# A change to a kernel

A Trainium2 kernel in raw Bass for eight cores. Each change is traced through the code before it is run; then its result is given, and at the end why.

## The inputs

From the reference program:

~~~python
kernel_name = 'mk_seq_preln_d1_jaxref_1024_43f8e2'
~~~

The reference program's inputs, by name, type and shape, before any split over the cores:

~~~text
L0_attn_x: float32 [8, 2048, 1024]
L0_attn_Wq: float32 [8, 16, 1024, 64]
L0_attn_bq: float32 [8, 16, 64]
L0_attn_Wk: float32 [8, 16, 1024, 64]
L0_attn_bk: float32 [8, 16, 64]
L0_attn_Wv: float32 [8, 16, 1024, 64]
L0_attn_bv: float32 [8, 16, 64]
L0_attn_Wo: float32 [8, 1024, 1024]
L0_attn_bo: float32 [8, 1024]
L0_attn_ln1_s: float32 [8, 1024]
L0_attn_ln1_b: float32 [8, 1024]
L0_attn_W1: float32 [8, 1024, 4096]
L0_attn_b1: float32 [8, 4096]
L0_attn_W2: float32 [8, 4096, 1024]
L0_attn_b2: float32 [8, 1024]
L0_attn_ln2_s: float32 [8, 1024]
L0_attn_ln2_b: float32 [8, 1024]
L0_ffn_norm_g: float32 [1024]
L0_ffn_norm_b: float32 [1024]
L0_ffn_slot_g: float32 [1024]
L0_ffn_slot_b: float32 [1024]
L0_ffn_scale: float32 [1]
L0_ffn_slot_embeds: float32 [16, 64, 1024]
L0_ffn_Wg: float32 [16, 1024, 2048]
L0_ffn_bg: float32 [16, 2048]
L0_ffn_Wu: float32 [16, 1024, 2048]
L0_ffn_bu: float32 [16, 2048]
L0_ffn_Wd: float32 [16, 2048, 1024]
L0_ffn_bd: float32 [16, 1024]
~~~

## The kernel

This version passes the check below. Parts that the changes do not touch are left out, as marked.

~~~python
import numpy as np
import concourse.bass as bass
import concourse.mybir as mybir
from concourse.bass_utils import run_bass_kernel_spmd
from contextlib import ExitStack
F32 = mybir.dt.float32
BF16 = mybir.dt.bfloat16
AF = mybir.ActivationFunctionType
ALU = mybir.AluOpType
AX = mybir.AxisListType
P, D, S = 128, 1024, 2048
DC, FC, NSUB = 8, 32, 8
NT, T = 4, 512
NEXP, SLOT, ES = 16, 64, 1024
# ... lines 15 to 18 left out
EBLK = 384
ESLOT = 8
BCOLS = 104
# ... lines 22 to 24 left out
C_EPST, C_EPSS, C_EPS2 = 88, 89, 90
C_SG, C_SB = 91, 99
C_MX, C_NM, C_SM, C_S1, C_RS = 0, 8, 16, 24, 26
C_MXB, C_NMB, C_SMB, C_S1B, C_RSB = 32, 40, 44, 52, 56
FC_NG, FC_NB, FC_SG, FC_SB, FC_SCALE, FC_M1, FC_M2 = 0, 8, 16, 24, 32, 40, 41
H_Z, H_E0, H_R0, H_E1, H_R1 = 12288, 14336, 14848, 15360, 15872
H_QF = (8192, 10240, 6144)
HB_EO, HB_DT, HB_SE, HB_XT, HB_EW = 0, 4096, 8192, 16384, 16384
# ... lines 33 to 41 left out
        for kind in "kvq":
# ... lines 43 to 52 left out
UNITS = [x for i in range(NSUB) for x in layer_units(i)]
AT = {x: u for u, x in enumerate(UNITS)}
NU = len(UNITS)
LAYER = NU // NSUB
UBANK, UBEFORE, AFTER_KVQ = [], [], {}
_in = {}
for _u, _x in enumerate(UNITS):
    _k = _u % LAYER
# ... lines 61 to 67 left out
for _x in UNITS:
    _kind = "o" if _x[0] == "d" else _x[0]
# ... lines 70 to 73 left out
        for j, kind in ((1, "k"), (2, "v"), (0, "q")):
# ... lines 75 to 81 left out
        for tiles in (((2,), (3,)) if i == NSUB - 1 and g == 1 else (both,)):
# ... lines 83 to 85 left out
BLOCKS = [x for i in range(NSUB) for x in layer_blocks(i)]
BLOCK = {x[0]: b for b, x in enumerate(BLOCKS)}
DRAM = [i * NBLK + x[1] for i in range(NSUB) for x in layer_blocks(i)]
DONE = [max(AT[y] for y in x[2]) for x in BLOCKS]
LAST = 2 * NSUB
END_TILES = [(LAST, 0), (LAST, 1), (LAST + 1, 0), (LAST + 1, 1), (LAST, 2), (LAST + 1, 2), (LAST, 3), (LAST + 1, 3)]
END_PAIRS = [(LAST, t, p) for p in range(4) for t in (0, 1)]
END_PAIRS += [(LAST + 1, t, p) for t in (0, 1) for p in range(4)]
END_PAIRS += [(LAST, 2, p) for p in range(4)] + [(LAST, 3, 0), (LAST, 3, 1)]
END_PAIRS += [(LAST + 1, 2, p) for p in range(4)] + [(LAST, 3, 2), (LAST, 3, 3)]
# ... lines 96 to 120 stand in the diff
    return FC if u < NU and UNITS[u][0] == "d" else DC
def later(u, count):
    while count > 0:
        u += 1
        count -= matmuls(u)
    return u
# ... lines 127 to 147 stand in the diff
        _list.sort(key=lambda x: pair_no(*x))
S0 = next(u for u in ROWS if ROWS[u] == (LAST, 0))
S2 = AT[("d", NSUB - 1, 0, 2)]
S3 = AT[("d", NSUB - 1, 0, 3)]
GROUPS = ((0, 1, 2, 3), (4, 5, 6), (7,))
YS = [("y", n, c, t) for n in range(2) for t in range(NT) for c in range(DC)]
# ... lines 154 to 194 left out
    for kind in "ts":
# ... lines 196 to 209 left out
PARTS = list(expert_units())
# ... lines 211 to 217 left out
for _x in PARTS:
    _kind = _x[0]
# ... lines 220 to 223 left out
    elif _kind == "b":
        BANK[_x] = 2 * (_x[1] % 2) + _x[2]
    elif _kind == "y":
        BANK[_x] = _turn % 4
        _turn += 1
    else:
        BANK[_x] = {"g": 4, "u": 5, "t": 6 + _x[-1], "s": 6 + _x[-1], "r": 6 + _x[-1], "c": 6 + _x[1] % 2,
# ... lines 231 to 236 stand in the diff
    ximg = nc.dram_tensor("ximg", [P, DC * S], F32, kind="ExternalInput").ap()
    wblk = nc.dram_tensor("wblk", [NSUB * NBLK, P, 1024], F32, kind="ExternalInput").ap()
    bblob = nc.dram_tensor("bblob", [P, NSUB * BCOLS], F32, kind="ExternalInput").ap()
    ident = nc.dram_tensor("ident", [P, P], F32, kind="ExternalInput").ap()
    seimg = nc.dram_tensor("seimg", [P, DC * ES], F32, kind="ExternalInput").ap()
    ewblk = nc.dram_tensor("ewblk", [EBLK, P, 2048], F32, kind="ExternalInput").ap()
    fcb = nc.dram_tensor("fcb", [P, 48], F32, kind="ExternalInput").ap()
    bgimg = nc.dram_tensor("bgimg", [P, 2560], F32, kind="ExternalInput").ap()
    selimg = nc.dram_tensor("selimg", [P, 1024], F32, kind="ExternalInput").ap()
    ewb = nc.dram_tensor("ewb", [EBLK, P, 2048], BF16).ap()
    seb = nc.dram_tensor("seb", [P, DC * ES], BF16).ap()
    bgb = nc.dram_tensor("bgb", [P, 2560], BF16).ap()
    xsp = nc.dram_tensor("xsp", [P, DC * 1024], F32).ap()
    y = nc.dram_tensor("y", [P, DC * S], F32, kind="ExternalOutput").ap()
    with ExitStack() as st:
        STREAM = st.enter_context(nc.sbuf_tensor("stream", [P, DC * S], F32))
        CONSTS = st.enter_context(nc.sbuf_tensor("consts", [P, 112], F32))
        IDENTB = st.enter_context(nc.sbuf_tensor("identb", [P, P], BF16))
        IDENTF = st.enter_context(nc.sbuf_tensor("identf", [P, P], F32))
        FCONST = st.enter_context(nc.sbuf_tensor("fconst", [P, 48], F32))
        XB = st.enter_context(nc.sbuf_tensor("xb", [P, DC * S], BF16))
        H = st.enter_context(nc.sbuf_tensor("h", [P, DC * S], F32))
        RING = st.enter_context(nc.sbuf_tensor("ring", [P, NSLOT * 1024], BF16))
        YB = st.enter_context(nc.sbuf_tensor("yb", [P, 4 * T], F32))
        SQ = st.enter_context(nc.sbuf_tensor("sq", [P, 4 * T], BF16))
        XP = st.enter_context(nc.sbuf_tensor("xp", [P, 2 * T], BF16))
        R = st.enter_context(nc.sbuf_tensor("rstd", [P, T], F32))
        MR = st.enter_context(nc.sbuf_tensor("mrstd", [P, T], F32))
        BIAS = st.enter_context(nc.sbuf_tensor("bias", [P, NSUB * BCOLS], F32))
        ONES = st.enter_context(nc.sbuf_tensor("ones", [P, P], BF16))
        PB = [st.enter_context(nc.psum_tensor(f"pb{j}", [P, T], F32)) for j in range(8)]
        HBF = H.ap().bitcast(BF16)
        XBF = XB.ap().bitcast(F32)
        SBF = STREAM.ap().bitcast(BF16)
        def sem(name):
            return st.enter_context(nc.semaphore(name))
        def ccol(c):
            return CONSTS[:, c:c + 1]
# ... lines 275 to 285 stand in the diff
        v_one, v_sg, p_u, p_stat = sem("v_one"), sem("v_sg"), sem("p_u"), sem("p_stat")
        a_k, a_q, v_kf, v_v, v_qf = sem("a_k"), sem("a_q"), sem("v_kf"), sem("v_v"), sem("v_qf")
        v_sum, a_z, v_att = sem("v_sum"), sem("a_z"), sem("v_att")
        a_g, v_r, a_sqp, v_xp, a_h = sem("a_g"), sem("v_r"), sem("a_sqp"), sem("v_xp"), sem("a_h")
        a_row, v_row, v_app, a_xb, v_aff = sem("a_row"), sem("v_row"), sem("v_app"), sem("a_xb"), sem("v_aff")
        a_x0, v_x0, a_xn = sem("a_x0"), sem("v_x0"), sem("a_xn")
        p_m, p_blk = sem("p_m"), sem("p_blk")
        v_x, a_x, v_mx, a_e, v_es, v_t, a_t = (sem("v_x"), sem("a_x"), sem("v_mx"), sem("a_e"), sem("v_es"),
                                               sem("v_t"), sem("a_t"))
        v_s, a_s, v_mb, a_f, v_fs, v_c = sem("v_s"), sem("a_s"), sem("v_mb"), sem("a_f"), sem("v_fs"), sem("v_c")
        a_gl, v_gu, v_gt, a_eo, v_y = sem("a_gl"), sem("v_gu"), sem("v_gt"), sem("a_eo"), sem("v_y")
        def bcol(i, c):
            return BIAS[:, i * BCOLS + c:i * BCOLS + c + 1]
        def hcols(c, n=T):
            return H[:, c:c + n]
        def att(c, t):
# ... lines 302 to 313 stand in the diff
            if t == 3:
                return H[:, 0:DC * T].rearrange("p (c s) -> p c s", c=DC)
            return XBF3[:, :, 0:T] if t < 2 else XBF3[:, :, T:2 * T]
        def xb(c, t):
            return XB[:, c * S + t * T: c * S + (t + 1) * T]
        def sums(t, j):
            return XBF3[:, 4 * j:4 * j + 4, t * 256:(t + 1) * 256].rearrange("p (c h) s -> p c h s", h=2)
        def quarters(x):
            return x.rearrange("p c (h s) -> p c h s", h=2)
        def ring(b):
            return RING[:, (b % NSLOT) * 1024:(b % NSLOT + 1) * 1024]
        def ew(b):
            if b < EMOVE:
                return SBF[:, (b % ESLOT) * 4096:(b % ESLOT) * 4096 + 2048]
            return HBF[:, HB_EW + (b % ESLOT) * 2048:HB_EW + (b % ESLOT + 1) * 2048]
        def loaded(b):
            if b < EMOVE:
                return ld_e[b % ESLOT], 16 * (b // ESLOT + 1)
# ... lines 332 to 343 stand in the diff
            return bank.ap().bitcast(BF16)[:, 0:1024]
        def e_slots(eb):
            return RING[:, RB_E + (eb % 2) * 2048:RB_E + (eb % 2 + 1) * 2048]
# ... lines 347 to 395 left out
        def msq_bank(t):
            return PB[4 + 2 * (t % 2)]
        def mean_bank(t):
# ... lines 399 to 415 stand in the diff
            sy.dma_start(out=x0_tile(1), in_=XI3[:, :, T:2 * T]).then_inc(ld_r[1], 16)
            sy.wait_ge(v_x0, 16)
            sy.dma_start(out=xsp.rearrange("p (c s) -> p c s", c=DC), in_=ST3[:, :, 0:2 * T]).then_inc(st_x, 16)
            sy.wait_ge(p_u, AT[("f", NSUB - 1, FC - 1, 3)] + 1)
# ... lines 420 to 433 stand in the diff
                if b == EMOVE:
                    sy.wait_ge(p_m, PART[("s", 7, 1)] + 1)
                if b == EMOVE + ESLOT:
                    sy.wait_ge(p_blk, EMOVE)
                    sy.dma_start(out=ST3[:, :, 0:2 * T],
                                 in_=xsp.rearrange("p (c s) -> p c s", c=DC)).then_inc(ld_rx, 16)
                if b >= ESLOT and not EMOVE <= b < EMOVE + ESLOT:
                    sy.wait_ge(p_blk, b - ESLOT + 1)
                sy.dma_start(out=ew(b), in_=ewb[b]).then_inc(loaded(b)[0], 16)
            Y3 = y.rearrange("p (c s) -> p c s", c=DC)
            for q in range(2):
                for t in range(NT):
                    sy.wait_ge(v_y, 64 + 16 * q + 4 * (t + 1))
                    sy.dma_start(out=Y3[:, 4 * q:4 * q + 4, t * T:(t + 1) * T],
# ... lines 448 to 455 stand in the diff
                gp.dma_start(out=ring(b), in_=wblk[DRAM[b]]).then_inc(ld_w[b % NSLOT], 16)
                for e in range(casts(b), casts(b + 1)):
                    gp.dma_start(out=ewb[e], in_=ewblk[e]).then_inc(ld_c, 16)
# ... lines 459 to 468 stand in the diff
            k = pair_no(n, t, p)
            te.wait_ge(a_sqp, k + 1)
            if p == 0 and tile_no(n, t) >= 2:
                te.wait_ge(v_row, 2 * BANK_TILE[tile_no(n, t)] + 2)
            if p == 0 and n % 2 == 1 and 0 < n < LAST and t < 2:
                for u in AFTER_KVQ[(n - 1) // 2][2 * t:2 * t + 2]:
                    te.wait_ge(emptied[UNITS[u][0]], NTH[UNITS[u]] + 1)
            for j in range(2):
# ... lines 477 to 488 stand in the diff
                    te.wait_ge(ld_w[b % NSLOT], 16 * (b // NSLOT + 1))
                return ring(b)
            for u in range(NU):
# ... lines 492 to 496 left out
                if kind in "kvq" and 18 <= u % LAYER < 26 and UBANK[u] in (4, 6):
                    te.wait_ge(v_row, 2 * tile_no(2 * i, 2 if UBANK[u] == 4 else 3) + 2)
                if kind in "kvq":
# ... lines 500 to 502 left out
                    for dc in range(DC):
                        last = mm(te, bank, w[:, dc * P:(dc + 1) * P], xb(dc, t), dc == 0, dc == DC - 1)
                    last.then_inc(p_u, 1)
                elif kind == "o":
# ... lines 507 to 518 left out
                    else:
                        if t == 2 and c == 0:
                            te.wait_ge(v_att, 16 * i + 16)
                        for hc in range(DC):
                            last = mm(te, bank, w[:, hc * P:(hc + 1) * P], att(hc, t), hc == 0, hc == DC - 1)
                        last.then_inc(p_u, 1)
                elif kind == "f":
# ... lines 526 to 528 left out
                    for dc in range(DC):
                        last = mm(te, bank, w[:, dc * P:(dc + 1) * P], xb(dc, t), dc == 0, dc == DC - 1)
                    last.then_inc(p_u, 1)
                else:
                    for q in range(4):
                        alone = i == NSUB - 1 and t >= 2
                        w = block((kind, i, t if alone else t - t % 2, c, q), alone or t % 2 == 0)
                        for j in range(8):
# ... lines 537 to 540 left out
                                te.wait_ge(a_h, NTH[("f", i, FC - 1, t)] + 1)
                            last = mm(te, bank, w[:, j * P:(j + 1) * P], h1(fc, t), fc == 0, fc == FC - 1)
# ... lines 543 to 548 stand in the diff
                    pe_stats(te, LAST + 1, 1, (u - S0 - 41) // 2)
                if u == S3 + 5:
                    for p in range(4):
                        pe_stats(te, LAST + 1, 2, p)
            pe_stats(te, LAST, 3, 3)
        def pe_experts(te):
# ... lines 555 to 564 left out
            for x in PARTS:
# ... lines 566 to 639 left out
                elif kind == "w":
                    _, p, dh, hf = x
                    te.wait_ge(v_gt, 2 * p + hf + 1)
                    for q in (2 * hf, 2 * hf + 1):
# ... lines 644 to 646 left out
                        for k in range(4):
                            for e in range(2):
                                o = (4 * q + k) * P + e * SLOT
                                last = mm(te, bank[e * SLOT:(e + 1) * SLOT, 0:T], YBB[:, o:o + SLOT],
# ... lines 651 to 653 left out
                    if hf == 1:
                        last = mm(te, bank[:, 0:T], pair_rows(dh, p), BDT[64 * dh:64 * dh + 48, :], False, True)
                else:
# ... lines 657 to 660 left out
                    for p in GROUPS[n]:
                        last = mm(te, bank[:, 0:T], HBF[:, HB_EO + p * D + c * P: HB_EO + p * D + (c + 1) * P],
                                  XB[:, p * S + t * T: p * S + (t + 1) * T], p == GROUPS[n][0], p == GROUPS[n][-1])
                if x in PART:
                    last.then_inc(p_m, 1)
        def act_squares(ac, n, t, p):
            k = pair_no(n, t, p)
            if n == LAST + 1:
# ... lines 669 to 683 stand in the diff
            elif k >= 2:
                ac.wait_ge(p_stat, k - 1)
# ... lines 686 to 694 stand in the diff
            ac.wait_ge(v_row, 2 * r + 1)
# ... lines 696 to 716 stand in the diff
                ac.activation(XB3[:, c:c + 1, t * T:(t + 1) * T], src, AF.Identity, bias=bcol(i, b + c),
                              scale=bcol(i, s + c)).then_inc(a_xb, 1)
        def act_x0(ac, t, c):
# ... lines 720 to 722 left out
            ac.activation(x, x, AF.Identity, bias=bcol(NSUB - 1, B_L2B + c)).then_inc(a_x0, 1)
        def act_xn(ac, t, c):
# ... lines 725 to 728 left out
            ac.activation(halves(XB3[:, c:c + 1, t * T:(t + 1) * T]), tmp[:, c % 4:c % 4 + 1], AF.Identity,
                          bias=FCONST[:, FC_NB + c:FC_NB + c + 1],
                          scale=FCONST[:, FC_NG + c:FC_NG + c + 1]).then_inc(a_xn, 1)
# ... lines 732 to 747 left out
        def act_z(ac, i, c, hf):
# ... lines 749 to 753 left out
                ac.wait_ge(v_att, k - 1)
            ac.activation(z, hcols(H_QF[c % 3] + 1024 * hf, 1024), AF.Ln, bias=ccol(C_EPSS),
# ... lines 756 to 779 stand in the diff
                kind, i, c, t = x
                bank = PB[UBANK[u]][:, 0:T]
                if kind == "k":
# ... lines 783 to 786 left out
                    ac.activation(hcols(H_R1), bank, AF.Relu, bias=bcol(i, B_BK + c)).then_inc(a_k, 1)
# ... lines 788 to 797 left out
                elif kind == "f":
                    ac.wait_ge(p_u, u + 1)
                    ac.activation(h1(c, t), bank, AF.Gelu_apprx_tanh, bias=bcol(i, B_B1 + c)).then_inc(a_h, 1)
                elif kind in "od":
                    n, b = (2 * i + 1, B_BO) if kind == "o" else (2 * i + 2, B_B2)
                    k = residual_no(n, t, c // 2)
                    ac.wait_ge(p_u, u + 1)
                    if u == S2:
# ... lines 806 to 814 stand in the diff
                    if n < LAST:
                        act_xb(ac, n, t, j)
                if u - 1 in ROWS:
# ... lines 818 to 823 stand in the diff
                if u == S3:
                    act_mean2(ac, LAST, 2)
                    act_rstd(ac, LAST, 2)
# ... lines 827 to 894 left out
        def dve_xp(ve, n, t, p):
            k = pair_no(n, t, p)
            if n == LAST + 1:
                ve.wait_ge(v_x0, 8 * t + 2 * p + 2)
            if (n, t) == (LAST + 1, 2):
                ve.wait_ge(v_x0, 24)
            elif k >= 2:
                ve.wait_ge(p_stat, k - 1)
            ve.tensor_tensor(xp_sum(n, t, p), tile_of(n, t, 2 * p, 2 * p + 1),
                             tile_of(n, t, 2 * p + 1, 2 * p + 2), ALU.add).then_inc(v_xp, 1)
        def dve_sum(ve, n, t, p):
            if p == 1:
                ve.tensor_tensor(sums(t, 0), quarters(xpair(t, 0)), quarters(xpair(t, 1)), ALU.add).then_inc(v_xs, 1)
            elif p > 1:
                ve.wait_ge(v_xs, xs_no(n, t, p - 1) + 1)
                ve.tensor_tensor(sums(t, 0), sums(t, 0), quarters(xpair(t, p)), ALU.add).then_inc(v_xs, 1)
        def dve_add(ve, n, t, p):
            if p == 0:
# ... lines 913 to 921 stand in the diff
                ve.wait_ge(p_stat, 4 * tile_no(n, t))
                ve.tensor_tensor(XP[:, T:2 * T].rearrange("p (h s) -> p h s", h=2), sums(t, 1)[:, 0], sums(t, 1)[:, 1],
                                 ALU.add)
                ve.tensor_tensor(XP[:, 0:T].rearrange("p (h s) -> p h s", h=2), sums(t, 0)[:, 0], sums(t, 0)[:, 1],
                                 ALU.add).then_inc(v_xp, 4)
        def dve_var(ve, n, t):
            ve.wait_ge(a_row, 3 * tile_no(n, t) + 1)
            ve.tensor_tensor(R[:], msq_bank(t)[:, 0:T], R[:], ALU.subtract).then_inc(v_row, 1)
        def dve_mr(ve, n, t):
            ve.wait_ge(a_row, 3 * tile_no(n, t) + 3)
            ve.tensor_tensor(MR[:], mean_bank(t)[:, 0:T], R[:], ALU.mult).then_inc(v_row, 1)
        def dve_apply(ve, n, t, j):
            r = tile_no(n, t)
            x = tile_of(n, t, 4 * (j // 2), 4 * (j // 2) + 4)
            out, rs, mrs = x, R[:].unsqueeze(1).broadcast_to([P, 4, T]), MR[:].unsqueeze(1).broadcast_to([P, 4, T])
            if (n, t) == (LAST + 1, 2):
                out, x = TMP3, halves(x)
                rs = R[:].rearrange("p (h s) -> p h s", h=2).unsqueeze(1).broadcast_to([P, 4, 2, T // 2])
                mrs = MR[:].rearrange("p (h s) -> p h s", h=2).unsqueeze(1).broadcast_to([P, 4, 2, T // 2])
            elif n == LAST + 1:
                out = YB3
            if j % 2 == 0:
                if n == LAST + 1:
                    if t < 2:
                        ve.wait_ge(v_r, 248)
                    elif t == 3:
                        ve.wait_ge(v_r, 256)
                    if (t, j) != (0, 0):
                        ve.wait_ge(a_xn, 8 * t + 2 * j)
                ve.tensor_tensor(out, x, rs, ALU.mult).then_inc(v_app, 1)
            else:
                ve.wait_ge(v_row, 2 * r + 2)
                ve.wait_ge(v_app, 4 * r + j)
                ve.tensor_tensor(out, out, mrs, ALU.subtract).then_inc(v_app, 1)
# ... lines 956 to 982 left out
        def dve_att(ve, i, c, hf):
            k = 16 * i + 2 * c + hf
            if c == 6 and hf == 0:
                ve.wait_ge(v_att, 16 * i + 12)
            ve.wait_ge(a_z, 2 * k + 2)
# ... lines 988 to 998 stand in the diff
            ve.tensor_scalar(CONSTS[:, C_SB:C_SB + 8], FCONST[:, FC_SB:FC_SB + 8], FCONST[:, FC_SCALE:FC_SCALE + 1],
# ... lines 1000 to 1028 stand in the diff
                kind, i, c, t = x
                bank = PB[UBANK[u]][:, 0:T]
                if kind == "k":
                    ve.wait_ge(a_k, NTH[x] + 1)
                    ve.scalar_tensor_tensor(hcols(H_E1), hcols(H_E1), 1.0, hcols(H_R1), ALU.min, ALU.add,
                                            accum_out=ccol(C_SK + 4 * c + t)).then_inc(v_kf, 1)
# ... lines 1035 to 1059 left out
                elif kind in "od" and c % 2 == 1:
# ... lines 1061 to 1063 left out
                    if p == 0:
                        if n == 1:
                            ve.wait_ge(a_xb, 8 * tile_no(0, t) + 8)
                        else:
# ... lines 1068 to 1077 stand in the diff
                    if u - 2 - 2 * j in ROWS:
                        n, t = ROWS[u - 2 - 2 * j]
                        dve_apply(ve, n, t, j)
                if u - 1 in ROWS:
                    dve_mr(ve, *ROWS[u - 1])
                if u in ROWS:
                    dve_var(ve, *ROWS[u])
# ... lines 1085 to 1092 stand in the diff
                    dve_mr(ve, LAST, 2)
                    dve_apply(ve, LAST, 2, 0)
                    dve_apply(ve, LAST, 2, 1)
                if u == S3 + 1:
                    dve_apply(ve, LAST, 2, 2)
# ... lines 1098 to 1110 left out
        def dve_experts(ve):
# ... lines 1112 to 1123 left out
            def scale_slots(eb):
                ve.wait_ge(a_e, 4 * eb + 4)
                ve.reduce_sum(ccol(C_S1 + eb % 2), CONSTS[:, C_SM + 4 * (eb % 2):C_SM + 4 * (eb % 2) + 4],
                              axis=AX.X).then_inc(v_es, 1)
                ve.wait_ge(v_es, 3 * eb + 1)
                ve.reciprocal(ccol(C_RS + eb % 2), ccol(C_S1 + eb % 2)).then_inc(v_es, 1)
                ve.wait_ge(v_es, 3 * eb + 2)
                ve.tensor_scalar(e_slots(eb), e_slots(eb), ccol(C_RS + eb % 2), None, ALU.mult).then_inc(v_es, 1)
            def scale_tokens(k):
                ve.wait_ge(a_f, 2 * k + 2)
                ve.reduce_sum(ccol(C_S1B + k % 4), CONSTS[:, C_SMB + 2 * (k % 4):C_SMB + 2 * (k % 4) + 2],
                              axis=AX.X).then_inc(v_fs, 1)
                ve.wait_ge(v_fs, 3 * k + 1)
# ... lines 1137 to 1142 stand in the diff
                    ve.wait_ge(p_m, m + 1)
                    o = HB_XT + x[1] * D
                    ve.tensor_copy(HBF[:, o:o + D], eight(bank)).then_inc(v_x, 1)
                elif kind == "a":
# ... lines 1147 to 1150 left out
                    ve.reduce_max(ccol(C_MX + 4 * (eb % 2) + t), bank[:, 0:T], axis=AX.X).then_inc(v_mx, 1)
                    if t == 3:
                        ve.wait_ge(v_mx, 5 * eb + 4)
# ... lines 1154 to 1160 stand in the diff
                    ve.wait_ge(p_m, m + 1)
                    ve.tensor_copy(slots(x[1], 0), four(bank)).then_inc(v_s, 1)
                elif kind == "b":
# ... lines 1164 to 1167 left out
                    ve.reduce_max(ccol(C_MXB + 2 * (k % 4) + h), bank[:, 0:T], axis=AX.X).then_inc(v_mb, 1)
                    if h == 1:
                        ve.wait_ge(v_mb, 3 * k + 2)
                        ve.reduce_max(ccol(C_NMB + k % 4), CONSTS[:, C_MXB + 2 * (k % 4):C_MXB + 2 * (k % 4) + 2],
# ... lines 1172 to 1178 stand in the diff
                elif kind == "u":
                    n = 4 * x[1] + x[2]
                    ve.wait_ge(p_m, m + 1)
                    ve.wait_ge(a_gl, n + 1)
                    if n >= 4:
# ... lines 1184 to 1189 stand in the diff
                    ve.tensor_copy(YBB[:, h * 1024:(h + 1) * 1024], eight(bank)).then_inc(v_gt, 1)
                elif kind == "y":
                    _, n, c, t = x
                    ve.wait_ge(p_m, m + 1)
                    xo = ST3[:, c, t * T:(t + 1) * T]
# ... lines 1195 to 1198 left out
                    ve.tensor_tensor(xo, xo, bank[:, 0:T], ALU.add).then_inc(v_y, 1)
# ... lines 1200 to 1301 left out
~~~

## The check

Each version is built for the chip and then run in the instruction-level simulator with its race detector on. The run must end, and the outputs must be finite and agree with the reference within bounds. A version can fail by a data race, a semaphore race, a deadlock, NaN or inf, wrong values, a read of memory that it has not written, or a refusal by the build. The simulator fills memory that was never written with NaN and refuses most reads of bytes that still belong to an earlier tile. The race detector takes semaphore waits and drains, with what follows from them, as order. Queue order serves between TensorE's matmuls and transposes, except in the row-tile case below; on another engine it does not order a compute instruction's write after an earlier compute instruction's read, whatever the distance. It also counts as data races, when nothing orders them, two engines on one PSUM bank and 32-partition quadrant, reads included; two matmuls from different row tiles of one tiling mode into one bank and quadrant; and two Pool instructions in which different Q7 cores both read or both write the same 16 partitions, the cores being counted from each operand's start partition. A wait on an engine's compute instruction covers its earlier compute instructions. Most reads of SBUF or PSUM bytes last written under another tensor's name are refused, padding included.

## Change 1, to the kernel above

~~~diff
--- before.py
+++ after.py
@@ -96,25 +96,27 @@
 END_PAIRS += [(LAST + 1, 3, p) for p in range(4)]
 def tile_no(n, t):
     if n >= LAST:
-        return 4 * LAST + 2 + END_TILES.index((n, t))
-    return 4 * n + t + (4 if n < 0 else 2)
+        return 4 * LAST + END_TILES.index((n, t))
+    return 4 * n + t
 def pair_no(n, t, p):
     if n >= LAST:
-        return 16 * LAST + 8 + END_PAIRS.index((n, t, p))
+        return 16 * LAST + END_PAIRS.index((n, t, p))
     if n > 0 and n % 2 == 0:
         return 4 * tile_no(n, t - t % 2) + 2 * p + t % 2
     return 4 * tile_no(n, t) + p
 def residual_no(n, t, p):
     if n == LAST:
         return 16 * (n - 1) + (2 * p + t if t < 2 else 4 * t + p)
-    return pair_no(n, t, p) - 24
-BANK_TILE = {r: r - 2 for r in range(2, 4 * LAST + 6)}
-BANK_TILE.update({4 * LAST + 6: 4 * LAST + 4, 4 * LAST + 7: 4 * LAST + 6, 4 * LAST + 8: 4 * LAST + 5,
-                  4 * LAST + 9: 4 * LAST + 8})
-def summed(n):
-    return 0 < n < 2 * NSUB and n % 2 == 0
+    return pair_no(n, t, p) - 16
+BANK_TILE = {r: r - 2 for r in range(2, 4 * LAST + 4)}
+BANK_TILE.update({4 * LAST + 4: 4 * LAST + 2, 4 * LAST + 5: 4 * LAST + 4, 4 * LAST + 6: 4 * LAST + 3,
+                  4 * LAST + 7: 4 * LAST + 6})
+def summed(n, t):
+    return 0 < n < 2 * NSUB and (n % 2 == 0 or t >= 2)
 def add_no(n, t, p):
-    return 12 * (n // 2 - 1) + 6 * (t // 2) + 2 * (p - 1) + t % 2
+    if n % 2:
+        return 18 * (n // 2) + 3 * (t - 2) + p - 1
+    return 18 * (n // 2 - 1) + 6 + 6 * (t // 2) + 2 * (p - 1) + t % 2
 def xs_no(n, t, p):
     return add_no(n, t, p)
 def matmuls(u):
@@ -127,21 +129,34 @@
 SQUARES, STATS = {}, {}
 ADDS = {}
 ROWS = {}
+SUMS = {}
+for _t in (2, 3):
+    _k = 0 if _t == 2 else 8
+    for _p in range(4):
+        SQUARES.setdefault(_k + _p // 2, []).append((0, _t, _p))
+        SUMS.setdefault(_k + _p // 2, []).append((0, _t, _p))
+        STATS.setdefault(_k + 1 + _p // 2, []).append((0, _t, _p))
+    ROWS[_k + 3] = (0, _t)
+SIDE = {AT[("f", _i, 0, 2)] + 26: _i for _i in range(7)}
+BIAS_PIECES = ((0, 1024), (1024, 2048), (2048, 2560))
 _prev = -100
 for _n in range(1, LAST + 1):
     _kind, _i = ("o", (_n - 1) // 2) if _n % 2 else ("d", _n // 2 - 1)
     for _t in range(NT):
         for _p in range(4):
             _end = AT[(_kind, _i, 2 * _p + 1, _t)]
-            SQUARES.setdefault(_end + (_kind == "o"), []).append((_n, _t, _p))
-            if summed(_n):
+            if _kind == "o" and _t >= 2:
+                _end = AT[("f", _i, 0, 0)] + 10 * _t - 18 + 2 * _p
+            SQUARES.setdefault(_end + (_kind == "o" and _t < 2), []).append((_n, _t, _p))
+            if summed(_n, _t):
                 ADDS.setdefault(_end + 1, []).append((_n, _t, _p))
                 if _p == 3:
                     STATS.setdefault(later(_end + 1, 24), []).append((_n, _t, _p))
+                    _sums = later(_end + 1, 24)
             else:
                 STATS.setdefault(later(_end, 24), []).append((_n, _t, _p))
         if _n < LAST or _t < 2:
-            _prev = max(_prev + 8, later(AT[(_kind, _i, 7, _t)] + summed(_n), 24))
+            _prev = max(_prev + 8, _sums if summed(_n, _t) else later(AT[(_kind, _i, 7, _t)], 24))
             ROWS[_prev] = (_n, _t)
 for _table in (SQUARES, STATS, ADDS):
     for _list in _table.values():
@@ -231,6 +246,18 @@
                     "w": 6 + _x[2] if _kind == "w" else 0}[_kind]
     BEFORE[_x] = [] if _kind == "w" and _x[3] == 1 else [_in[BANK[_x]]]
     _in[BANK[_x]] = _x
+SCALES = {}
+_todo = []
+for _x in PARTS:
+    if _x[0] in "ab" and _x[2] == (3 if _x[0] == "a" else 1):
+        _todo.append(_x[:2])
+    elif _x[0] == "u":
+        SCALES[_x], _todo = _todo, []
+    elif _x[0] == "c" or _x[0] == "t" and _x[2] == 0:
+        _y = ("b" if _x[0] == "c" else "a", _x[1])
+        if _y in _todo:
+            SCALES[_x] = [_y]
+            _todo.remove(_y)
 YNO = {_x: k for k, _x in enumerate(x for x in PARTS if x[0] == "y")}
 def build_nc():
     nc = bass.Bass("TRN2", target_bir_lowering=False)
@@ -275,11 +302,12 @@
         ST3 = STREAM.ap().rearrange("p (c s) -> p c s", c=DC)
         def mm(te, out, w, x, start, stop):
             return te.matmul(out, w, x, start=start, stop=stop, skip_group_check=True)
-        ld_se, ld_b, ld_id, ld_fc, st_se = sem("ld_se"), sem("ld_b"), sem("ld_id"), sem("ld_fc"), sem("st_se")
+        ld_sq, ld_b, ld_id, ld_fc, st_se = sem("ld_sq"), sem("ld_b"), sem("ld_id"), sem("ld_fc"), sem("st_se")
         ld_x = [sem(f"ld_x{t}") for t in range(NT)]
         ld_w = [sem(f"ld_w{j}") for j in range(NSLOT)]
         ld_r = [sem(f"ld_r{t}") for t in range(NT)]
-        ld_c, ld_s2, ld_bg, ld_bd, st_y = sem("ld_c"), sem("ld_s2"), sem("ld_bg"), sem("ld_bd"), sem("st_y")
+        ld_c, ld_s2, ld_bd, st_y = sem("ld_c"), sem("ld_s2"), sem("ld_bd"), sem("st_y")
+        v_se, a_se, p_se = sem("v_se"), sem("a_se"), sem("p_se")
         st_bg, ld_sel, st_x, ld_rx = sem("st_bg"), sem("ld_sel"), sem("st_x"), sem("ld_rx")
         ld_e = [sem(f"ld_e{j}") for j in range(2 * ESLOT)]
         v_id, v_tab, v_xs, v_ss = sem("v_id"), sem("v_tab"), sem("v_xs"), sem("v_ss")
@@ -302,12 +330,11 @@
             return HBF[:, c * S + t * T: c * S + (t + 1) * T]
         def h1(fc, t):
             return HBF[:, fc * 1024 + (t % 2) * T: fc * 1024 + (t % 2) * T + T]
-        H3 = H[:, 0:DC * ES].rearrange("p (c s) -> p c s", c=DC)
         XBF3 = XBF.rearrange("p (c s) -> p c s", c=DC)
         XB3 = XB.ap().rearrange("p (c s) -> p c s", c=DC)
         YB3 = YB.ap().rearrange("p (c s) -> p c s", c=4)
         def tile_of(n, t, lo, hi):
-            return (H3 if n < 0 else ST3)[:, lo:hi, t * T:(t + 1) * T]
+            return ST3[:, lo:hi, t * T:(t + 1) * T]
         def xpair(t, p):
             return tile_of(0, t, 2 * p, 2 * p + 2)
         def x0_tile(t):
@@ -332,12 +359,17 @@
             return ld_e[ESLOT + b % ESLOT], 16 * ((b - EMOVE) // ESLOT + 1)
         def two(buf, j):
             return buf[:, j * 2 * T:(j + 1) * 2 * T].rearrange("p (c s) -> p c s", c=2)
-        FIRST = [(-1, 0), (-1, 1)] + [(0, t) for t in range(NT)]
+        SE3 = YB.ap().rearrange("p (c s) -> p c s", c=DC)
+        SEQ3 = SQ.ap().rearrange("p (c s) -> p c s", c=DC)
+        SEX3 = XP.ap().rearrange("p (c s) -> p c s", c=4)
+        SEI3 = seimg.rearrange("p (c s) -> p c s", c=DC)
+        SEB3 = seb.rearrange("p (c s) -> p c s", c=DC)
+        Q = T // 2
         YBB = YB.ap().bitcast(BF16)
         BGT = YBB[:, 2048:4096]
         BDT = BIAS.ap().bitcast(BF16)[:, 0:T]
         SEL = XP
-        TAB, RAW, REST = XB[:, 0:2560], XBF[:, 2048:4608], XBF[:, 4608:7168]
+        RAW, TAB = YB[:, 0:1024], YBB[:, 2048:3072]
         def half_bf(bank, k):
             return bank.ap().bitcast(BF16)[:, k * P:(k + 1) * P]
         def eight(bank):
@@ -399,17 +431,24 @@
             return PB[5 + 2 * (t % 2)]
         XI3 = ximg.rearrange("p (c s) -> p c s", c=DC)
         def sync(sy):
+            for t in range(2):
+                sy.dma_start(out=ST3[:, :, t * T:(t + 1) * T], in_=XI3[:, :, t * T:(t + 1) * T]).then_inc(ld_x[t], 16)
+            sy.dma_start(out=BIAS[:], in_=bblob).then_inc(ld_b, 16)
+            for t in range(2, NT):
+                sy.dma_start(out=ST3[:, :, t * T:(t + 1) * T], in_=XI3[:, :, t * T:(t + 1) * T]).then_inc(ld_x[t], 16)
             sy.dma_start(out=FCONST[:], in_=fcb).then_inc(ld_fc, 16)
             sy.dma_start(out=IDENTF[:], in_=ident).then_inc(ld_id, 16)
-            sy.dma_start(out=RAW, in_=bgimg).then_inc(ld_bg, 16)
-            sy.dma_start(out=H[:, 0:DC * ES], in_=seimg).then_inc(ld_se, 16)
-            for t in range(NT):
-                sy.dma_start(out=ST3[:, :, t * T:(t + 1) * T], in_=XI3[:, :, t * T:(t + 1) * T]).then_inc(ld_x[t], 16)
-            sy.dma_start(out=BIAS[:], in_=bblob).then_inc(ld_b, 16)
-            sy.wait_ge(v_tab, 4)
-            sy.dma_start(out=bgb, in_=TAB).then_inc(st_bg, 16)
-            sy.wait_ge(a_xb, 16)
-            sy.dma_start(out=seb, in_=HBF[:, 16384:16384 + DC * ES]).then_inc(st_se, 16)
+            for i in range(7):
+                sy.wait_ge(v_r, residual_no(2 * i + 2, 1, 3) + 1)
+                if i < 4:
+                    sy.dma_start(out=SE3, in_=SEI3[:, :, i * Q:(i + 1) * Q]).then_inc(ld_sq, 16)
+                    sy.wait_ge(a_se, 12 * (i + 1))
+                    sy.dma_start(out=SEB3[:, :, i * Q:(i + 1) * Q], in_=SEQ3).then_inc(st_se, 16)
+                else:
+                    lo, hi = BIAS_PIECES[i - 4]
+                    sy.dma_start(out=RAW[:, 0:hi - lo], in_=bgimg[:, lo:hi]).then_inc(ld_sq, 16)
+                    sy.wait_ge(v_tab, 4 * (i - 3))
+                    sy.dma_start(out=bgb[:, lo:hi], in_=TAB[:, 0:hi - lo]).then_inc(st_bg, 16)
             sy.wait_ge(p_u, AT[("f", NSUB - 1, FC - 1, 1)] + 1)
             sy.dma_start(out=x0_tile(0), in_=XI3[:, :, 0:T]).then_inc(ld_r[0], 16)
             sy.wait_ge(v_x0, 8)
@@ -420,14 +459,14 @@
             sy.dma_start(out=x0_tile(2), in_=XI3[:, :, 2 * T:3 * T]).then_inc(ld_r[2], 16)
             sy.wait_ge(p_u, NU)
             sy.dma_start(out=x0_tile(3), in_=XI3[:, :, 3 * T:4 * T]).then_inc(ld_r[3], 16)
-            sy.wait_ge(st_se, 16)
+            sy.wait_ge(st_se, 64)
             sy.dma_start(out=HBF[:, HB_SE:HB_SE + DC * ES], in_=seb).then_inc(ld_s2, 16)
             sy.wait_ge(st_x, 16)
             sy.wait_ge(v_app, 4 * tile_no(LAST + 1, 1) + 4)
             sy.wait_ge(ld_c, 16 * EBLK)
             for b in range(EBLK):
                 if b == ESLOT:
-                    sy.wait_ge(st_bg, 16)
+                    sy.wait_ge(st_bg, 48)
                     sy.wait_ge(a_xn, 32)
                     sy.dma_start(out=BGT, in_=bgb[:, 0:2048]).then_inc(ld_bd, 16)
                     sy.dma_start(out=BDT, in_=bgb[:, 2048:2560]).then_inc(ld_bd, 16)
@@ -448,8 +487,10 @@
                                  in_=ST3[:, 4 * q:4 * q + 4, t * T:(t + 1) * T]).then_inc(st_y, 16)
             sy.wait_ge(st_y, 16 * 2 * NT)
         def casts(b):
-            return min(EBLK, b * EBLK // BLOCK[("f", NSUB - 1, 0, 0)])
+            lo, hi = BLOCK[("o", 0, 0)], BLOCK[("f", NSUB - 1, 0, 0)]
+            return min(EBLK, max(0, b - lo) * EBLK // (hi - lo))
         def gpsimd(gp):
+            gp.wait_ge(ld_x[1], 16)
             for b in range(len(BLOCKS)):
                 if b >= NSLOT:
                     gp.wait_ge(p_u, DONE[b - NSLOT] + 1)
@@ -459,10 +500,12 @@
             gp.wait_ge(a_xn, 32)
             gp.dma_start(out=SEL[:], in_=selimg).then_inc(ld_sel, 16)
         def pe_stats(te, n, t, p):
-            if summed(n):
+            if summed(n, t):
                 r = tile_no(n, t)
                 te.wait_ge(v_xp, 4 * r + 4)
                 te.wait_ge(v_row, 2 * BANK_TILE[r] + 2)
+                if n % 2 == 0 and n <= 8 and t == 2:
+                    te.wait_ge(v_se, 5 * (n // 2) - 2)
                 mm(te, msq_bank(t)[:, 0:T], ONES[:], XP[:, T:2 * T], True, True)
                 mm(te, mean_bank(t)[:, 0:T], ONES[:], XP[:, 0:T], True, True).then_inc(p_stat, 4)
                 return
@@ -477,12 +520,21 @@
                 mm(te, msq_bank(t)[:, 0:T], ONES[:], sq_pair(n, t, p)[:, j, :], p == 0 and j == 0, p == 3 and j == 1)
             te.wait_ge(v_xp, k + 1)
             mm(te, mean_bank(t)[:, 0:T], ONES[:], xp_sum(n, t, p)[:, 0, :], p == 0, p == 3).then_inc(p_stat, 1)
+        def pe_side(te, i):
+            if i < 4:
+                te.wait_ge(v_row, 2 * tile_no(2 * i + 2, 0) + 2)
+                te.wait_ge(a_se, 12 * i + 1)
+                for c in range(DC):
+                    mm(te, msq_bank(0)[:, 0:Q], ONES[:], SEQ3[:, c, :], c == 0, c == DC - 1)
+                te.wait_ge(v_se, 5 * i + 1)
+                for c in range(4):
+                    last = mm(te, mean_bank(0)[:, 0:Q], ONES[:], SEX3[:, c, :], c == 0, c == 3)
+                last.then_inc(p_se, 1)
         def pe_layers(te):
             te.wait_ge(v_one, 1)
-            for n, tiles in ((-1, 2), (0, NT)):
-                for t in range(tiles):
-                    for p in range(4):
-                        pe_stats(te, n, t, p)
+            for t in range(2):
+                for p in range(4):
+                    pe_stats(te, 0, t, p)
             def block(key, first):
                 b = BLOCK[key]
                 if first:
@@ -543,6 +595,8 @@
                     last.then_inc(p_u, 1)
                 for n, t, p in STATS.get(u, ()):
                     pe_stats(te, n, t, p)
+                if u - 3 in SIDE:
+                    pe_side(te, SIDE[u - 3])
                 if u - S0 in (25, 27, 29, 31):
                     pe_stats(te, LAST + 1, 0, (u - S0 - 25) // 2)
                 if u - S0 in (41, 43, 45, 47):
@@ -669,15 +723,17 @@
                 ac.wait_ge(v_x0, 8 * t + 2 * p + 2)
             elif n > 0:
                 ac.wait_ge(v_r, residual_no(n, t, p) + 1)
-            if summed(n):
+            if summed(n, t):
                 if p == 0:
                     ac.activation(sums(t, 1), quarters(tile_of(n, t, 0, 2)), AF.Square).then_inc(a_sqp, 1)
                     return
-                if p == 1:
-                    ac.wait_ge(p_stat, 4 * tile_no(n, 0))
+                if p == 1 and t == 2 and n % 2 == 0 and n <= 8:
+                    ac.wait_ge(st_se, 16 * (n // 2))
+                if p == 1 and t == 2 * (n % 2):
+                    ac.wait_ge(p_stat, 4 * tile_no(n, 2 * (n % 2)))
                 if add_no(n, t, p) >= 2:
                     ac.wait_ge(v_ss, add_no(n, t, p) - 1)
-                ac.activation(two(SQ, t % 2), tile_of(n, t, 2 * p, 2 * p + 2), AF.Square).then_inc(a_sqp, 1)
+                ac.activation(two(SQ, add_no(n, t, p) % 2), tile_of(n, t, 2 * p, 2 * p + 2), AF.Square).then_inc(a_sqp, 1)
                 return
             if (n, t) == (LAST + 1, 2):
                 ac.wait_ge(v_x0, 24)
@@ -686,9 +742,11 @@
             ac.activation(sq_pair(n, t, p), tile_of(n, t, 2 * p, 2 * p + 2), AF.Square).then_inc(a_sqp, 1)
         def act_mean2(ac, n, t):
             r = tile_no(n, t)
-            ac.wait_ge(p_stat, 4 * r + 4 if summed(n) else pair_no(n, t, 3) + 1)
+            ac.wait_ge(p_stat, 4 * r + 4 if summed(n, t) else pair_no(n, t, 3) + 1)
             if r > 0:
                 ac.wait_ge(v_app, 4 * r)
+            if n % 2 == 0 and 0 < n <= 8 and t == 2:
+                ac.wait_ge(v_se, 5 * (n // 2))
             ac.activation(R[:], mean_bank(t)[:, 0:T], AF.Square).then_inc(a_row, 1)
         def act_rstd(ac, n, t):
             r = tile_no(n, t)
@@ -696,21 +754,13 @@
             if n == LAST + 1:
                 ac.activation(R[:], R[:], AF.Ln, bias=ccol(C_EPS2), scale=1.0 + EPS_TOP).then_inc(a_row, 1)
             else:
-                ac.activation(R[:], R[:], AF.Ln, bias=ccol(C_EPST if n <= 0 else C_EPSS)).then_inc(a_row, 1)
+                ac.activation(R[:], R[:], AF.Ln, bias=ccol(C_EPST if n == 0 else C_EPSS)).then_inc(a_row, 1)
             ac.wait_ge(a_row, 3 * r + 2)
             ac.activation(R[:], R[:], AF.Exp, scale=-0.5).then_inc(a_row, 1)
         def act_xb(ac, n, t, c):
             ac.wait_ge(v_app, 4 * tile_no(n, t) + 2 * (c // 4) + 2)
             src = tile_of(n, t, c, c + 1)
-            if n < 0:
-                o = 16384 + c * ES + t * T
-                if c == 0 and t == 0:
-                    ac.wait_ge(v_sg, 2)
-                ac.activation(HBF[:, o:o + T].unsqueeze(1), src, AF.Identity, bias=ccol(C_SB + c),
-                              scale=ccol(C_SG + c)).then_inc(a_xb, 1)
-            elif n == 0:
-                if c == 0 and t == 0:
-                    ac.wait_ge(st_bg, 16)
+            if n == 0:
                 ac.activation(XB3[:, c:c + 1, t * T:(t + 1) * T], src, AF.Identity).then_inc(a_xb, 1)
             else:
                 i, s, b = (n - 1) // 2, B_L1S if n % 2 else B_L2S, B_L1B if n % 2 else B_L2B
@@ -756,24 +806,42 @@
                           scale=ccol(C_SUMK + c)).then_inc(a_z, 1)
             ac.wait_ge(a_z, 2 * k + 1)
             ac.activation(z, z, AF.Exp, scale=-1.0).then_inc(a_z, 1)
+        def act_side(ac, i, d):
+            if i >= 4:
+                return
+            if d == 0:
+                ac.wait_ge(ld_sq, 16 * (i + 1))
+                ac.wait_ge(p_stat, 4 * tile_no(2 * i + 2, 1) + 4)
+                ac.activation(SEQ3, SE3, AF.Square).then_inc(a_se, 1)
+            if d == 5:
+                ac.wait_ge(p_se, i + 1)
+                ac.wait_ge(v_app, 4 * tile_no(2 * i + 2, 1) + 4)
+                ac.activation(R[:, 0:Q], mean_bank(0)[:, 0:Q], AF.Square).then_inc(a_se, 1)
+            if d == 6:
+                ac.wait_ge(v_se, 5 * i + 2)
+                ac.activation(R[:, 0:Q], R[:, 0:Q], AF.Ln, bias=ccol(C_EPST)).then_inc(a_se, 1)
+                ac.wait_ge(a_se, 12 * i + 3)
+                ac.activation(R[:, 0:Q], R[:, 0:Q], AF.Exp, scale=-0.5).then_inc(a_se, 1)
+            if 10 <= d < 14:
+                if d == 10:
+                    ac.wait_ge(v_sg, 2)
+                    ac.wait_ge(v_se, 5 * i + 5)
+                for c in (2 * d - 20, 2 * d - 19):
+                    ac.activation(SEQ3[:, c, :], SE3[:, c, :], AF.Identity, bias=ccol(C_SB + c),
+                                  scale=ccol(C_SG + c)).then_inc(a_se, 1)
         def act_layers(ac):
             ac.wait_ge(v_one, 1)
-            ac.wait_ge(ld_se, 16)
-            for p in range(4):
-                act_squares(ac, -1, 0, p)
-            for k, (n, t) in enumerate(FIRST):
-                if k + 1 < len(FIRST):
-                    n2, t2 = FIRST[k + 1]
-                    if n2 == 0:
-                        ac.wait_ge(ld_x[t2], 16)
-                    for p in range(4):
-                        act_squares(ac, n2, t2, p)
-                act_mean2(ac, n, t)
-                act_rstd(ac, n, t)
-                if (n, t) == (-1, 0):
-                    ac.wait_ge(ld_fc, 16)
-                for c in range(DC):
-                    act_xb(ac, n, t, c)
+            for t in range(2):
+                ac.wait_ge(ld_x[t], 16)
+                for p in range(4):
+                    act_squares(ac, 0, t, p)
+                if t == 1:
+                    for c in range(DC):
+                        act_xb(ac, 0, 0, c)
+                act_mean2(ac, 0, t)
+                act_rstd(ac, 0, t)
+            for c in range(DC):
+                act_xb(ac, 0, 1, c)
             ac.wait_ge(ld_b, 16)
             for u in range(NU):
                 x = UNITS[u]
@@ -806,9 +874,13 @@
                         ac.wait_ge(a_xn, 16)
                     if k >= 2:
                         ac.wait_ge(v_r, k - 1)
+                    if kind == "d" and c == 0 and t == 2 and 4 <= i < 7:
+                        ac.wait_ge(st_bg, 16 * (i - 3))
                     ac.activation(YB[:, ((k % 2) * 2 + c % 2) * T:((k % 2) * 2 + c % 2 + 1) * T], bank,
                                   AF.Gelu_apprx_tanh, bias=bcol(i, b + c)).then_inc(a_g, 1)
                 for n, t, p in SQUARES.get(u, ()):
+                    if n == 0:
+                        ac.wait_ge(ld_x[t], 16)
                     act_squares(ac, n, t, p)
                 for j in range(DC):
                     n, t = ROWS.get(u - 5 - j, (LAST, 0))
@@ -818,6 +890,9 @@
                     act_rstd(ac, *ROWS[u - 1])
                 if u in ROWS:
                     act_mean2(ac, *ROWS[u])
+                for d in (0, 5, 6, 10, 11, 12, 13):
+                    if u - d in SIDE:
+                        act_side(ac, SIDE[u - d], d)
                 act_last(ac, u - S0)
                 if 0 <= u - S2 < 8:
                     act_x0(ac, 2, u - S2)
@@ -913,9 +988,11 @@
                 return
             k = add_no(n, t, p)
             ve.wait_ge(a_sqp, pair_no(n, t, p) + 1)
-            if k >= 2:
+            if n % 2 and p > 1:
+                ve.wait_ge(v_ss, k)
+            elif k >= 2:
                 ve.wait_ge(v_ss, k - 1)
-            ve.tensor_tensor(sums(t, 1), sums(t, 1), quarters(two(SQ, t % 2)), ALU.add).then_inc(v_ss, 1)
+            ve.tensor_tensor(sums(t, 1), sums(t, 1), quarters(two(SQ, k % 2)), ALU.add).then_inc(v_ss, 1)
             if p == 3:
                 ve.wait_ge(v_xs, xs_no(n, t, 3) + 1)
                 ve.wait_ge(v_ss, k + 1)
@@ -988,11 +1065,48 @@
             ve.scalar_tensor_tensor(HBF[:, c * S + hf * 1024: c * S + hf * 1024 + 1024],
                                     hcols(H_QF[c % 3] + 1024 * hf, 1024), ccol(C_KV + c),
                                     hcols(H_Z + 1024 * hf, 1024), ALU.mult, ALU.mult).then_inc(v_att, 1)
+        def dve_side(ve, i, d):
+            if d == 0:
+                ve.wait_ge(ld_sq, 16 * (i + 1))
+            if i >= 4:
+                if d == 0:
+                    m, (lo, hi) = 4 * (i - 4), BIAS_PIECES[i - 4]
+                    raw, tab = RAW[:, 0:hi - lo], TAB[:, 0:hi - lo]
+                    ve.tensor_copy(tab, raw).then_inc(v_tab, 1)
+                    ve.wait_ge(v_tab, m + 1)
+                    ve.scalar_tensor_tensor(raw, tab, FCONST[:, FC_M1:FC_M1 + 1], raw, ALU.mult, ALU.add).then_inc(v_tab, 1)
+                    ve.wait_ge(v_tab, m + 2)
+                    ve.tensor_copy(tab, raw).then_inc(v_tab, 1)
+                    ve.wait_ge(v_tab, m + 3)
+                    ve.scalar_tensor_tensor(tab, tab, FCONST[:, FC_M2:FC_M2 + 1], raw, ALU.mult, ALU.add).then_inc(v_tab, 1)
+                return
+            if d == 0:
+                ve.wait_ge(p_stat, 4 * tile_no(2 * i + 2, 1) + 4)
+                pairs = SE3.rearrange("p (c h) s -> p c h s", h=2)
+                ve.tensor_tensor(SEX3, pairs[:, :, 0], pairs[:, :, 1], ALU.add).then_inc(v_se, 1)
+            if d == 5:
+                ve.wait_ge(a_se, 12 * i + 2)
+                ve.tensor_tensor(R[:, 0:Q], msq_bank(0)[:, 0:Q], R[:, 0:Q], ALU.subtract).then_inc(v_se, 1)
+            if d == 6:
+                ve.wait_ge(a_se, 12 * i + 4)
+                ve.tensor_tensor(MR[:, 0:Q], mean_bank(0)[:, 0:Q], R[:, 0:Q], ALU.mult).then_inc(v_se, 1)
+            if d == 8:
+                ve.tensor_tensor(SE3, SE3, R[:, 0:Q].unsqueeze(1).broadcast_to([P, DC, Q]), ALU.mult).then_inc(v_se, 1)
+                ve.wait_ge(v_se, 5 * i + 4)
+                ve.tensor_tensor(SE3, SE3, MR[:, 0:Q].unsqueeze(1).broadcast_to([P, DC, Q]), ALU.subtract).then_inc(v_se, 1)
         def dve_layers(ve):
             ve.memset(ccol(C_EPST), EPS_TOP)
             ve.memset(ccol(C_EPSS), EPS_SUB)
             ve.memset(ccol(C_EPS2), EPS_TOP * EPS_TOP)
             ve.memset(ONES[:], 1.0 / D).then_inc(v_one, 1)
+            for t in range(2):
+                ve.wait_ge(ld_x[t], 16)
+                for p in range(4):
+                    dve_xp(ve, 0, t, p)
+                dve_var(ve, 0, t)
+                dve_mr(ve, 0, t)
+                for j in range(4):
+                    dve_apply(ve, 0, t, j)
             ve.wait_ge(ld_fc, 16)
             ve.tensor_scalar(CONSTS[:, C_SG:C_SG + 8], FCONST[:, FC_SG:FC_SG + 8], FCONST[:, FC_SCALE:FC_SCALE + 1],
                              None, ALU.mult).then_inc(v_sg, 1)
@@ -1000,29 +1114,6 @@
                              None, ALU.mult).then_inc(v_sg, 1)
             ve.wait_ge(ld_id, 16)
             ve.tensor_copy(IDENTB[:], IDENTF[:]).then_inc(v_id, 1)
-            ve.wait_ge(ld_bg, 16)
-            ve.tensor_copy(TAB, RAW).then_inc(v_tab, 1)
-            ve.wait_ge(v_tab, 1)
-            ve.scalar_tensor_tensor(REST, TAB, FCONST[:, FC_M1:FC_M1 + 1], RAW, ALU.mult, ALU.add).then_inc(v_tab, 1)
-            ve.wait_ge(v_tab, 2)
-            ve.tensor_copy(TAB, REST).then_inc(v_tab, 1)
-            ve.wait_ge(v_tab, 3)
-            ve.scalar_tensor_tensor(TAB, TAB, FCONST[:, FC_M2:FC_M2 + 1], REST, ALU.mult, ALU.add).then_inc(v_tab, 1)
-            ve.wait_ge(ld_se, 16)
-            for p in range(4):
-                dve_xp(ve, -1, 0, p)
-            for k, (n, t) in enumerate(FIRST):
-                if k + 1 < len(FIRST):
-                    n2, t2 = FIRST[k + 1]
-                    if n2 == 0:
-                        ve.wait_ge(ld_x[t2], 16)
-                    for p in range(4):
-                        dve_xp(ve, n2, t2, p)
-                dve_var(ve, n, t)
-                dve_mr(ve, n, t)
-                for j in range(4):
-                    dve_apply(ve, n, t, j)
-            ve.wait_ge(st_se, 16)
             ve.wait_ge(ld_b, 16)
             for u in range(NU):
                 x = UNITS[u]
@@ -1068,10 +1159,13 @@
                             ve.wait_ge(v_aff, 32 * (n - 2) + 8 * t + 8)
                     ve.tensor_tensor(xpair(t, p), xpair(t, p), two(YB, k % 2), ALU.add).then_inc(v_r, 1)
                     ve.wait_ge(v_r, k + 1)
-                    if summed(n):
+                    if summed(n, t):
                         dve_sum(ve, n, t, p)
                     else:
                         dve_xp(ve, n, t, p)
+                for n, t, p in SUMS.get(u, ()):
+                    ve.wait_ge(ld_x[t], 16)
+                    dve_xp(ve, n, t, p)
                 for n, t, p in ADDS.get(u, ()):
                     dve_add(ve, n, t, p)
                 for j in range(4):
@@ -1085,8 +1179,11 @@
                 for c in range(DC):
                     if u - 24 - c in ROWS:
                         n, t = ROWS[u - 24 - c]
-                        if n < LAST:
+                        if 0 < n < LAST:
                             dve_affine(ve, n, t, c)
+                for d in (0, 5, 6, 8):
+                    if u - d in SIDE:
+                        dve_side(ve, SIDE[u - d], d)
                 dve_last(ve, u - S0)
                 if u == S3:
                     dve_var(ve, LAST, 2)
@@ -1137,6 +1234,12 @@
                 ve.reciprocal(ccol(C_RSB + k % 4), ccol(C_S1B + k % 4)).then_inc(v_fs, 1)
                 ve.wait_ge(v_fs, 3 * k + 2)
                 ve.tensor_scalar(e_tokens(k), e_tokens(k), ccol(C_RSB + k % 4), None, ALU.mult).then_inc(v_fs, 1)
+            def scales(x):
+                for kind, k in SCALES.get(x, ()):
+                    if kind == "a":
+                        scale_slots(k)
+                    else:
+                        scale_tokens(k)
             for x in PARTS:
                 m, kind, bank = PART.get(x), x[0], PB[BANK[x]]
                 if kind == "x" and x[1] in (12, 14):
@@ -1154,7 +1257,7 @@
                         ve.reduce_max(ccol(C_NM + eb % 2), CONSTS[:, C_MX + 4 * (eb % 2):C_MX + 4 * (eb % 2) + 4],
                                       axis=AX.X, negate=True).then_inc(v_mx, 1)
                 elif kind == "t" and x[2] == 0:
-                    scale_slots(x[1])
+                    scales(x)
                     ve.wait_ge(p_m, m + 1)
                     ve.tensor_copy(dispatch(x[1], 0), eight(bank)).then_inc(v_t, 1)
                 elif kind == "s" and x[2] == 0:
@@ -1172,7 +1275,7 @@
                                       axis=AX.X, negate=True).then_inc(v_mb, 1)
                 elif kind == "c":
                     k = x[1]
-                    scale_tokens(k)
+                    scales(x)
                     ve.wait_ge(p_m, m + 1)
                     ve.tensor_copy(XB3[:, :, k * P:(k + 1) * P],
                                    eight(bank).rearrange("p (e s) -> p e s", e=8)).then_inc(v_c, 1)
@@ -1184,6 +1287,7 @@
                         ve.wait_ge(p_m, PART[("r", x[1] - 1, x[2] // 2)] + 1)
                     ve.tensor_tensor(SQ[:, x[2] * T:(x[2] + 1) * T], (MR if n % 2 else R)[:], bank[:, 0:T],
                                      ALU.mult).then_inc(v_gu, 1)
+                    scales(x)
                 elif kind == "r":
                     _, p, h = x
                     ve.wait_ge(p_m, m + 1)
~~~

### Trace

1. Hunks in order.
- Numbering: `tile_no`, `pair_no`, `residual_no`, `BANK_TILE`, `summed(n, t)`, `add_no` lose the two SE tiles; odd n with t>=2 becomes summed.
- Schedule tables: `SUMS`, `SIDE`, `BIAS_PIECES`; squares of o tiles 2, 3 move into f units.
- `SCALES`: expert softmax scaling moves earlier.
- Semaphores: `ld_sq, v_se, a_se, p_se` added; `ld_se, ld_bg` dropped. `H3`/`FIRST` dropped; `SE3` (YB), `SEQ3` (SQ), `SEX3` (XP), `RAW`/`TAB` (YB).
- `sync`: x first, then a loop of 7 side loads and stores; final counts 64 and 48.
- `casts`: start at the first o block; `gpsimd` waits on `ld_x[1]`.
- PE: summed stats wait, `pe_side` in PB4/PB5, startup only tiles 0, 1.
- ACT: SQ slot by `add_no`, new waits, `act_side`, new startup.
- DVE: `dve_add` wait, `dve_side`, new startup, `SUMS`, affine guarded by `0 < n`, `scales`.

2. Numbering. LAST=16, so END tiles are 64..71: (16,2)=68 follows (17,0)=66 in PB4/5; 69 follows 68; (16,3)=70 follows (17,1)=67; 71 follows 70. The updated dict gives those four pairs. `residual_no` drops 24 to 16: n=1 starts at pair 16, residual 0. `a_xb` no longer counts SE, so `8 * tile_no(0, t) + 8` matches.

3. `add_no`: n=1 gives 0..5, n=2 gives 6..17, n=3 starts at 18. Even n keep k%2 = t%2. Slot reuse: ACT waits `v_ss >= k-1`, meaning add k-2 is done. Does odd n race in place on `sums(t, 1)`? For p>1 `ve.wait_ge(v_ss, k)` orders the previous add; p=1 follows the ACT write by `a_sqp`. For even n the same tile's previous add is k-2, covered by `k - 1`.

4. Odd n, t>=2 puts sums into xb bytes of tile t. Does PE still read them for k, v, q? The residual on DVE follows `a_g`, which follows `p_u` of an o unit, and PE completes matmuls in order. ACT's p=0 Square waits `v_r`. The first SQ use (t=2, p=1) waits `p_stat >= 4*tile_no(n,2)`, so the matmuls of tiles 0, 1 that read SQ are done. XP is guarded by `p_stat` in `dve_add`. Stats come at f+12 and about f+22, with rows there; `act_xb` of tile 3 ends near f+34, ahead of the second f group.

5. Startup. DVE tile 0 does xp, then var waits `a_row 1`. ACT: squares 0..3, pairs 2, 3 wait p_stat 1, 2; mean2 waits p_stat 4. Then ACT squares tile 1: pair 6 waits p_stat 5, needing xp of pair 4, which DVE issues after its four applies of tile 0; those need only `rstd` of tile 0, already issued. No cycle. `act_xb(0,0)` then waits on applies, and mean2 of tile 1 waits `v_app 4`.

6. Tiles (0,2), (0,3) inside the units. Unit 0: pairs 8, 9 wait p_stat 7, 8. Unit 1: pairs 10, 11 wait p_stat 9, 10; PE issues pairs 8, 9 after unit 1, whose matmuls need no later ACT step visible. Rows at 3 and 11 put xb at units 8..15 and 16..23. Later layers have rows at L-1 and L+7, four units sooner. Could unit 15 or 23 read those tiles before ACT reaches them? The unit order is left out; the `18 <= u % LAYER < 26` test on PB4/PB6 waits `v_row` for these tiles, reached at units 4 and 12. The xb order stays a residual risk.

7. SIDE timing. For d of tiles 0, 1: stats of tile 0 at f0+2, rows about f0+2 and f0+10, xb of tile 1 ends about f0+22. SIDE starts at f0+26 and ends at +13, before d of tile 2 at f0+64.

8. YB. `sync` waits `v_r` of (2i+2,1,3): every gelu in YB is consumed. i=0 gives `ld_sq` 16, i=6 gives 112; each DVE wait matches `16 * (i + 1)`. Does ACT's later gelu into YB race its own SE3 reads at d=13? Queue order is not enough, but PE waits `a_h` of ("f",i,FC-1,t), issued after those reads, before the last matmuls of the first d unit, and ACT waits `p_u`. For i>=4 `ac.wait_ge(st_bg, 16 * (i - 3))` covers the store. Piece widths 1024, 1024, 512 fit RAW bytes 0..4095 and TAB 4096..6143.

9. SQ and XP in the side job. Both ACT and DVE wait `p_stat` of tile 1 first. PE reads SEQ3 after `a_se 12i+1`, SEX3 after `v_se 5i+1`. ACT rewrites SEQ3 at d=10 after having waited `p_se`. The store reads SQ; its next writer, (n,2,p=1), waits `st_se 16*(n//2)`. a_se adds 1+1+1+1+8 = 12, the count `sync` expects.

10. R, MR, PB4, PB5. ACT writes R after `v_app` of tile 1. DVE subtract waits a_se 12i+2, Ln waits v_se 5i+2, Exp waits 12i+3, DVE multiply waits 12i+4. DVE's SE3 write at d=8 against its own SE3 read: ordered through PE's `v_se`, ACT's `p_se`, DVE's `a_se`. The MR read waits 5i+4, which covers 5i+3. PSUM reads: ACT on PB5, then DVE on PB5 after 12i+4. The Trainium skill's PSUM page says two engines in one bank and quadrant collide, reads included; here they are ordered. PE re-enters for (n,2) at v_se 5i+3, after the last bank read; mean2 of (n,2) waits 5i+5, so R is free, and MR's next write follows through `a_row`.

11. PE's `v_row` wait for tile 0 guards PB4/PB5 before the side matmuls. The f units' bank numbers are left out.

12. Removed waits. `st_se` before the layers guarded H, which SE no longer uses; `st_bg` guarded XB, which the tables left. ACT's `ld_fc` goes, but `v_sg` at d=10 follows DVE's `ld_fc`, so late FCONST reads are ordered.

13. `casts`: negative values clamp to 0 and the end reaches EBLK, so `16 * EBLK` arrives. The key ("o",0,0) is defined in left-out lines.

14. `SCALES` moves each scaling to the first u after it, at latest its old place; list order keeps 3eb+1 and 3k+1 in order. It waits `a_e`/`a_f`; ACT's order there is left out, but ACT's exps need maxima that DVE produced earlier.

15. Weighing: no printed place leaves an access unordered. The riskiest is the reuse of SQ and YB around SIDE, closed by `ac.wait_ge(st_se, 16 * (n // 2))`, the `st_bg` wait and the `a_h` to `p_u` chain. The remaining doubt is a hang from the unseen unit order in layer 0 or the expert ACT order. The forecast is a pass.

Verdict before the run: it passes the check (chance of passing: 78 in 100).

### Result

The version passed the check.

## Why change 1 passed

A near version failed with a data race:

~~~text
RaceCondition: Single-core race (core 0)
READ(rstd) without proper synchronization with prior op WRITE(rstd) which is Activation instruction #458, but this READ is only synchronized with Activation instructions through #456.
Prior Instruction I-39016 : ACT Activation out=[dt.float32@rstd_set:[[512, 128], [1, 256]]] in=[dt.float32@rstd_set:[[512, 128], [1, 256]], dt.float32@consts_set+88:[[112, 128], [1, 1]], 1, 0] func=ActivationFunctionType.Ln 
Current Instruction I-39017 : ACT Activation out=[dt.float32@rstd_set:[[512, 128], [1, 256]]] in=[dt.float32@rstd_set:[[512, 128], [1, 256]], 0, -0.5, 0] func=ActivationFunctionType.Exp  update:S[a_se]++1
~~~

From that version to this one:

~~~diff
--- before.py
+++ after.py
@@ -443,5 +443,5 @@
                 if i < 4:
                     sy.dma_start(out=SE3, in_=SEI3[:, :, i * Q:(i + 1) * Q]).then_inc(ld_sq, 16)
-                    sy.wait_ge(a_se, 11 * (i + 1))
+                    sy.wait_ge(a_se, 12 * (i + 1))
                     sy.dma_start(out=SEB3[:, :, i * Q:(i + 1) * Q], in_=SEQ3).then_inc(st_se, 16)
                 else:
@@ -524,5 +524,5 @@
             if i < 4:
                 te.wait_ge(v_row, 2 * tile_no(2 * i + 2, 0) + 2)
-                te.wait_ge(a_se, 11 * i + 1)
+                te.wait_ge(a_se, 12 * i + 1)
                 for c in range(DC):
                     mm(te, msq_bank(0)[:, 0:Q], ONES[:], SEQ3[:, c, :], c == 0, c == DC - 1)
@@ -808,5 +808,4 @@
             ac.activation(z, z, AF.Exp, scale=-1.0).then_inc(a_z, 1)
         def act_side(ac, i, d):
-            a = 11 * i
             if i >= 4:
                 return
@@ -821,5 +820,6 @@
             if d == 6:
                 ac.wait_ge(v_se, 5 * i + 2)
-                ac.activation(R[:, 0:Q], R[:, 0:Q], AF.Ln, bias=ccol(C_EPST))
+                ac.activation(R[:, 0:Q], R[:, 0:Q], AF.Ln, bias=ccol(C_EPST)).then_inc(a_se, 1)
+                ac.wait_ge(a_se, 12 * i + 3)
                 ac.activation(R[:, 0:Q], R[:, 0:Q], AF.Exp, scale=-0.5).then_inc(a_se, 1)
             if 10 <= d < 14:
@@ -1086,8 +1086,8 @@
                 ve.tensor_tensor(SEX3, pairs[:, :, 0], pairs[:, :, 1], ALU.add).then_inc(v_se, 1)
             if d == 5:
-                ve.wait_ge(a_se, 11 * i + 2)
+                ve.wait_ge(a_se, 12 * i + 2)
                 ve.tensor_tensor(R[:, 0:Q], msq_bank(0)[:, 0:Q], R[:, 0:Q], ALU.subtract).then_inc(v_se, 1)
             if d == 6:
-                ve.wait_ge(a_se, 11 * i + 3)
+                ve.wait_ge(a_se, 12 * i + 4)
                 ve.tensor_tensor(MR[:, 0:Q], mean_bank(0)[:, 0:Q], R[:, 0:Q], ALU.mult).then_inc(v_se, 1)
             if d == 8:
~~~

The version holds because every in-place step on `R[:, 0:Q]` in the side job has its own wait. In `act_side` at d=6, Ln now ends in `.then_inc(a_se, 1)`. `ac.wait_ge(a_se, 12 * i + 3)` then stands before Exp reads the same columns.

The count works out: Square makes 12i+1, the mean square 12i+2, Ln 12i+3, Exp 12i+4, and eight Identity activations bring it to 12i+12. That matches `sy.wait_ge(a_se, 12 * (i + 1))`, PE's `12 * i + 1`, and DVE's `12 * i + 2` and `12 * i + 4`.

The near version issued Ln with no increment and Exp directly after it. Its message names that pair on rstd: Ln #458 writes, Exp reads, yet ACT is synchronised only through #456. That bound likely comes from `ac.wait_ge(v_se, 5 * i + 2)`, whose DVE producer had waited only for the mean square.

The rule comes from the message and the check: ACT's queue order does not order a read after a write. The Trainium skill's VectorE page points the same way: a ScalarE accumulator output used as the next op's `scale`, with no semaphore between the two, was measured stale. Whether this Ln and Exp would misread on a chip is not run.

The trace in hindsight. Step 10 decided it: it lists "Ln waits v_se 5i+2, Exp waits 12i+3, DVE multiply waits 12i+4", and of these the near version lacked the wait between Ln and Exp. Step 9's total, "1+1+1+1+8 = 12", recounts correctly.

Steps 6 and 7 rest on a unit order that is left out, step 11 on bank numbers left out, step 13 on unseen block definitions, and step 14 on ACT's unseen expert order. The pass settles the doubts about a hang and about xb order in layer 0 under this check, but nothing about a chip. Step 15 named SQ and YB reuse as the riskiest access; the near run shows the R chain was the one that broke.

To carry over. When a change adds an in-place chain on one engine other than TensorE, check that each link increments a semaphore and the next waits for it, or that a drain or another wait that follows from it orders the two, then recount every other wait on that semaphore.
